# A change to a kernel

A Trainium2 kernel in raw Bass. Each change is traced through the code before it is run; then its result is given, and at the end why.

## The inputs

From the reference program:

~~~python
kernel_name = 'mk_adj_preln_d2_adj_r2_6bee4f'
~~~

The reference program's inputs, by name, type and shape:

~~~text
x: float32 [16, 512, 256]
adj: int32 [16, 512, 512]
L0_gnn_W1: float32 [256, 512]
L0_gnn_att_src1: float32 [4, 128]
L0_gnn_att_dst1: float32 [4, 128]
L0_gnn_b1: float32 [512]
L0_gnn_W2: float32 [512, 256]
L0_gnn_att_src2: float32 [1, 256]
L0_gnn_att_dst2: float32 [1, 256]
L0_gnn_b2: float32 [256]
L1_gnn_W: float32 [256, 256]
L1_gnn_a: float32 [512, 1]
~~~

## The kernel

This version passes the check below. Parts that the changes do not touch are left out, as marked.

~~~python
from contextlib import ExitStack
from typing import NamedTuple
import concourse.bass as bass
from concourse import mybir
P = 128
F32 = mybir.dt.float32
F32R = mybir.dt.float32r
BF16 = mybir.dt.bfloat16
I32 = mybir.dt.int32
ALU = mybir.AluOpType
ACT = mybir.ActivationFunctionType
AX = mybir.AxisListType
BATCHES = 16
NODES = 512
DIM = 256
HEADS = 4
HEAD_DIM = 128
WIDE = HEADS * HEAD_DIM
NC = NODES // P
KC = DIM // P
EPS = 1e-5
SETTLED = {"after": 1, "front": 10, "back": 12, "tail": 2}
SLOPE = 0.2
FALL = 1.0 - SLOPE
GRAPHS = {"after": -1, "front": 0, "back": 1, "tail": 2}
class Graph(NamedTuple):
    n: object
    half: object
    slot: int
# ... lines 30 to 32 left out
        self.looped = even is not None
# ... lines 34 to 40 left out
        self.after, self.front, self.back, self.tail = graph(-1), graph(0), graph(1), graph(2)
# ... lines 42 to 47 left out
class Ring:
    def __init__(self, *order):
        self.order = order
        self.of = {g: sum(c for _, graph, c in order if graph == g) for g in GRAPHS}
        assert sum(self.of.values()) % 2 == 0
    def before(self, s):
        n = count_before(s, self.of)
        return n, (self.of["after"] + self.of["back"]) % 2 if s.looped else n % 2
    def use(self, s, name, i=0):
        at = i
        for what, graph, count in self.order:
            if what == name:
                break
            if s.has(graph):
                at += count
        base, odd = self.before(s)
        return base + at, (odd + at) % 2
    def last(self, s, back):
        base, odd = self.before(s)
        return base - back, (odd + back) % 2
def older(use):
    return not isinstance(use, int) or use >= 2
TURN = Ring(("elu3", "back", 1), ("mask", "front", 2), ("elu0", "front", 1),
            ("hn2", "back", KC), ("elu1", "front", 1), ("hn1", "after", KC), ("elu2", "front", 1))
# ... lines 72 to 77 stand in the diff
def steps(engine, step):
    for t in range(-1, 2):
        step(Step(t))
    with engine.Fori(0, (BATCHES - 4) // 2) as i:
        for t in range(2):
            step(Step(t, i))
    for t in range(BATCHES - 2, BATCHES + 2):
        step(Step(t))
def gat_block(nc, x, adj, W1, src1, dst1, b1, W2, src2, dst2, b2, W3, a3, out):
    with ExitStack() as ctx:
        def sb(name, shape, dt=F32):
            return ctx.enter_context(nc.sbuf_tensor(name, shape, dt))
        def bank(name):
            return ctx.enter_context(nc.psum_tensor(name, [P, 512], F32))
        def sem(name):
            return ctx.enter_context(nc.semaphore(name))
        ident = sb("ident", [P, P])
# ... lines 95 to 110 stand in the diff
        count = [sb(f"count{s}", [P, NC]) for s in range(2)]
        keep = sb("keep", [P, NC])
        empty = sb("empty", [P, NC])
        class Norm:
            def __init__(self, name):
                self.halves = sb(f"halves_{name}", [P, NC, 6])
                self.stats = sb(f"stats_{name}", [P, NC, 2])
# ... lines 118 to 124 stand in the diff
                self.heads = heads
# ... lines 126 to 143 stand in the diff
        rz1 = sb("rz1", [P, 2 * HEADS, 2])
# ... lines 145 to 159 stand in the diff
        turn_b = [bank(f"turn{i}") for i in range(2)]
        proj_b = [bank(f"proj{i}") for i in range(2)]
        sums_b = [bank(f"sums{i}") for i in range(2)]
        rows_b = [bank(f"rows{i}") for i in range(2)]
# ... lines 164 to 175 stand in the diff
        mask_made = sem("mask_made")
        xb_made = sem("xb_made")
        var_made = [sem(f"var_made{i}") for i in range(2)]
# ... lines 179 to 184 stand in the diff
        prob_full = [sem(f"prob_full{i}") for i in range(3)]
        cols_made = [sem(f"cols_made{i}") for i in range(3)]
        diag_made = [sem(f"diag_made{i}") for i in range(3)]
        q_made = [sem(f"q_made{i}") for i in range(2)]
        split_made = [sem(f"split_made{i}") for i in range(3)]
        r_made = [sem(f"r_made{i}") for i in range(2)]
        y1_made = sem("y1_made")
        y2_made = sem("y2_made")
        y3_made = sem("y3_made")
        ez_made = sem("ez_made")
        elu_made = sem("elu_made")
        low_row_made = sem("low_row_made")
        expo_made = sem("expo_made")
        e3_made = sem("e3_made")
        rz3_made = sem("rz3_made")
        small_made = sem("small_made")
        out_made = sem("out_made")
        x_v = x.rearrange("b (c p) d -> b p c d", p=P)
        adj_v = adj.rearrange("b (c p) d -> b p c d", p=P)
        out_v = out.rearrange("b (c p) d -> b p c d", p=P)
        def spread(row):
            return row.to_broadcast([P, row.shape[1]])
        block = ctx.enter_context(nc.Block())
        @block.sync
# ... lines 209 to 248 stand in the diff
            nc.gpsimd.memset(half_power[:], -0.5)
            nc.gpsimd.memset(eps[:], EPS)
            nc.gpsimd.memset(ident[:], 0.0).then_inc(pool_settled, 1)
# ... lines 252 to 254 left out
                                    pattern=[[-1, P]], channel_multiplier=1).then_inc(pool_consts, 1)
            for lift in (0, 32):
                nc.gpsimd.affine_select(out=pick_f, in_=pick_f, compare_op=ALU.not_equal, fill=1.0, base=-lift,
# ... lines 258 to 263 stand in the diff
                                        ).then_inc(eps_added[which], 1)
# ... lines 265 to 271 stand in the diff
                        g, at = h // 2, h % 2 * HEAD_DIM
                        nc.gpsimd.tensor_tensor(
# ... lines 274 to 279 stand in the diff
                    if s.looped or s.tail.n > 0:
                        pool.wait_ge(out_stored, s.tail.n * 16)
                    nc.gpsimd.tensor_tensor(o[:], small[:], xb[s.tail.slot][:], ALU.add).then_inc(out_made, 1)
                if s.front:
                    if s.tail:
                        pool.wait_ge(out_made, s.tail.n + 1)
                    if not s.looped and s.t == 0:
                        pool.wait_ge(w_loaded, 16 * 8)
                    pool.wait_ge(x_loaded[s.front.slot], s.front.half * 16 + 16)
# ... lines 289 to 298 stand in the diff
            def from_proj(s, name, i, dst):
# ... lines 300 to 314 stand in the diff
                act.wait_ge(rows_free, use + 1)
                nc.scalar.activation(sc.r[:], sc.rel[:], ACT.Exp, scale=FALL)
                nc.scalar.activation(low, sc.rel[:], ACT.Exp, scale=SLOPE).then_inc(r_made[which], 1)
            def elu_exp(h, use):
# ... lines 319 to 328 stand in the diff
                nc.scalar.activation(small[:, 2 * a:2 * a + 2, :], sums_b[b][:].rearrange("p (c f) -> p c f", c=2),
                                     ACT.Copy, scale=SLOPE).then_inc(small_made, 1)
            def mask_turned(s, j):
                use, b = TURN.use(s, "mask", j)
                act.wait_ge(turn_full, use + 1)
                for k in range(2):
                    c = 2 * j + k
                    last = nc.scalar.activation(maskT[s.front.slot][:, c, :],
                                                turn_b[b][:].bitcast(BF16)[:, k * NODES:(k + 1) * NODES], ACT.Copy,
                                                accum_out=count[s.front.slot][:, c:c + 1])
# ... lines 339 to 348 stand in the diff
            def step(s):
                if s.front:
                    if s.looped or s.t != 0:
                        act.wait_ge(y1_made, s.front.n * HEADS)
                    proj1(s, 0)
                if s.tail:
                    use, b = ROWS.use(s, "q3")
                    act.wait_ge(rows_full, use + 1)
                    nc.scalar.activation(low_row[:], rows_b[b][:], ACT.Copy, scale=SLOPE).then_inc(low_row_made, 1)
# ... lines 358 to 385 left out
                if s.back:
                    from_proj(s, "proj2", 3, xl2[:, 3, :])
                if s.front:
                    mask_turned(s, 0)
                    mask_turned(s, 1)
                if s.back:
                    q_row(s, "2", 1, sc2)
# ... lines 393 to 403 stand in the diff
                    elu_exp(0, SUMS.use(s, "head0", 1)[0])
                    elu_turned(s, 0)
                    elu_exp(1, SUMS.use(s, "head1", 1)[0])
                if s.back:
                    relu_turned(s, "hn2", norm2)
                if s.front:
                    elu_turned(s, 1)
                if s.back:
                    for c in range(NC):
                        from_proj(s, "proj3", c, xl3[:, c, :])
                if s.front:
                    elu_exp(2, SUMS.use(s, "head2", 1)[0])
                if s.after:
                    relu_turned(s, "hn1", norm1)
                if s.front:
# ... lines 419 to 424 stand in the diff
            settled = [0]
            def settle(instruction):
                settled[0] = settled[0] + 1
                instruction.then_inc(dve_settled, 1)
                dve.wait_ge(dve_settled, settled[0])
            nc.vector.memset(minus_one[:], -1.0)
            nc.vector.memset(ones[:], 1.0)
            for sc in (sc1, sc2, sc3):
                nc.vector.memset(sc.cols[:], 0.0)
                nc.vector.memset(sc.diag[:], 0.0)
                nc.vector.memset(sc.split[:].bitcast(F32), 0.0)
            dve.wait_ge(pool_consts, 1)
            nc.vector.tensor_copy(ident_b[:], ident[:])
            prepared = [0]
            def weights_settle(instruction):
# ... lines 440 to 465 stand in the diff
                    last = nc.vector.bn_stats(norm.halves[:, c, :], src[:, c, :])
                settle(last)
            def moments(which, norm):
                for c in range(NC):
                    last = nc.vector.bn_aggr(norm.stats[:, c, :], norm.halves[:, c, :])
                last.then_inc(var_made[which], 1)
            def normalise(b, which, norm, src):
                dve.wait_ge(rstd_made[which], b.n + 1)
                for c in range(NC):
                    last = nc.vector.tensor_scalar(norm.out[:, c, :], src[:, c, :], norm.stats[:, c, 0:1],
                                                   norm.rstd[:, c:c + 1], ALU.subtract, ALU.mult)
                last.then_inc(hn_made[which], 1)
            def rows_of(s, b, name, which, sc):
                use, k = ROWS.use(s, "rows" + name)
                dve.wait_ge(rows_full, use + 1)
                h = sc.heads
# ... lines 482 to 504 stand in the diff
                dve.wait_ge(rows_full, use + 1)
                h = sc.heads
                nc.vector.tensor_tensor(sc.rel[:], sc.cols[:, :, 0:h],
                                        rows_b[k][:, None, 0:h].to_broadcast([P, NC, h]), ALU.add
                                        ).then_inc(rows_free, 1)
            def weights(s, b, name, i, which, sc, into, chunks=range(NC)):
                row, k = ROWS.use(s, name)
                if chunks[0] == 0:
                    dve.wait_ge(rows_full, row + 1)
# ... lines 514 to 518 left out
                if chunks[-1] == NC - 1:
                    nc.vector.engine_nop().then_inc(rows_free, 1)
            def head_weights(s, h, chunks=range(NC)):
                weights(s, s.front, f"q1_{h}", h, 0, sc1, prob1[h % 2], chunks)
            def head_out(h, uses):
                for a, (use, k) in enumerate(uses):
# ... lines 525 to 527 left out
                    for c in range(2):
                        last = nc.vector.scalar_tensor_tensor(
                            out=z1[h % 2][:, 2 * a + c, :], in0=S[:, c, 0:HEAD_DIM], scalar=rz1[:, 2 * h + a, c:c + 1],
                            in1=bias1[:, h * HEAD_DIM:(h + 1) * HEAD_DIM], op0=ALU.mult, op1=ALU.add)
                    last.then_inc(sums_free, 1)
            def elu_out(s, b, h):
                dve.wait_ge(ez_made, b.n * HEADS + (h + 1))
                if h == 2:
                    use, _ = TURN.use(s, "elu0")
                    dve.wait_ge(turn_full, use + 1)
                nc.vector.scalar_tensor_tensor(out=elu[h % 2][:], in0=ez[h % 2][:], scalar=1.0, in1=z1[h % 2][:],
                                               op0=ALU.min, op1=ALU.max).then_inc(elu_made, 1)
            def layer_out(s, c):
                use, k = SUMS.use(s, "sum2", c)
                dve.wait_ge(sums_full, use + 1)
                settle(nc.vector.reciprocal(rz2[:, c:c + 1], sums_b[k][:, DIM:DIM + 1]))
                if c == 0:
                    dve.wait_ge(xb_made, s.back.n + 1)
                x1 = xb[s.back.slot][:, c, :]
                nc.vector.scalar_tensor_tensor(out=x1, in0=sums_b[k][:, 0:DIM], scalar=rz2[:, c:c + 1],
                                               in1=x1, op0=ALU.mult, op1=ALU.add).then_inc(sums_free, 1)
            def weights3(s, c):
# ... lines 550 to 556 stand in the diff
            def leaky_sums(s, a):
                use, k = SUMS.use(s, "sum3", a)
# ... lines 559 to 562 left out
            def columns(s, name, n, src, sc):
                use, _ = PROJ.use(s, "proj" + name, n - 1)
                dve.wait_ge(proj_free, use + 1)
                if name == "1":
                    for g in range(2):
                        nc.vector.tensor_copy(sc.cols[:, :, 2 * g:2 * g + 2], src[:, :, g, 256:258])
                        last = nc.vector.tensor_copy(sc.cols[:, :, 32 + 2 * g:34 + 2 * g], src[:, :, g, 258:260])
                else:
                    nc.vector.tensor_copy(sc.cols[:, :, 0:1], src[:, :, DIM:DIM + 1])
                    last = nc.vector.tensor_copy(sc.cols[:, :, 32:33], src[:, :, DIM + 1:DIM + 2])
                last.then_inc(cols_made[int(name) - 1], 1)
            def step(s):
# ... lines 575 to 578 left out
                if s.tail:
                    use, k = ROWS.use(s, "shift3")
                    dve.wait_ge(rows_full, use + 1)
                    nc.vector.tensor_scalar(low_col[:], sc3.cols[:, :, 32], rows_b[k][:, 0:1], 0.0,
                                            ALU.subtract, ALU.max).then_inc(rows_free, 1)
                    dve.wait_ge(rows_free, use + 1)
                    nc.vector.tensor_scalar(keep[:], count[s.tail.slot][:], 1.0, None, ALU.min)
                    settle(nc.vector.tensor_scalar(low_col[:], low_col[:], -FALL, None, ALU.mult))
                    settle(nc.vector.tensor_scalar(empty[:], keep[:], -1.0, 1.0, ALU.mult, ALU.add))
                if s.back:
                    head_out(3, [SUMS.last(s, 2), SUMS.last(s, 1)])
                if s.tail:
# ... lines 591 to 597 stand in the diff
                if s.back:
                    elu_out(s, s.back, 3)
# ... lines 600 to 610 left out
                if s.front:
                    use, _ = TURN.use(s, "mask", 1)
                    dve.wait_ge(turn_full, use + 1)
                    for c in range(NC):
                        own = mask[s.front.slot][:, c, c * P:(c + 1) * P]
                        last = nc.vector.tensor_tensor(own, own, ident_b[:], ALU.max)
# ... lines 617 to 619 left out
                if s.after:
                    k = s.after.slot
                    dve.wait_ge(x_loaded[k], s.after.half * 16 + 16)
# ... lines 623 to 657 left out
                if s.back:
                    layer_out(s, 3)
                    use, _ = SUMS.use(s, "sum2", NC - 1)
# ... lines 661 to 668 left out
                if s.back:
                    normalise(s.back, 1, norm2, xb[s.back.slot])
# ... lines 671 to 673 left out
                if s.after:
                    normalise(s.after, 0, norm1, x_in[s.after.slot])
                if s.front:
# ... lines 677 to 684 stand in the diff
                    columns(s, "3", NC, xl3, sc3)
                    rows_of(s, s.back, "3", 2, sc3)
                    split(s.back, 2, sc3)
                assert s.looped or settled[0] - begun == sum(SETTLED[g] for g in SETTLED if s.has(g))
            steps(dve, step)
        @block.tensor
        def _(pe):
            def turn_bank(s, name, i=0):
                use, b = TURN.use(s, name, i)
                if older(use):
                    pe.wait_ge(turn_free, use - 1)
                return turn_b[b]
            def rows_bank(s, name):
# ... lines 698 to 700 left out
                return rows_b[b]
            def turn_nodes(s, b, name, which, norm):
                pe.wait_ge(hn_made[which], b.n + 1)
                for k in range(KC):
                    T = turn_bank(s, name, k)
# ... lines 706 to 718 stand in the diff
                R = rows_bank(s, "rows" + name)
                for c in range(NC):
                    last = nc.tensor.transpose(R[:, c * P:(c + 1) * P], sc.cols[:, c, :], ident[:])
                last.then_inc(rows_full, 1)
            def shift(s, b, name, which, sc):
                pe.wait_ge(diag_made[which], b.n + 1)
                R = rows_bank(s, "shift" + name)
                nc.tensor.matmul(R[:, 0:sc.heads], ones[:], sc.diag[:, 0:sc.heads], start=True, stop=True
                                 ).then_inc(rows_full, 1)
            def spread_row(s, b, name, i, which, sc):
                pe.wait_ge(split_made[which], b.n + 1)
                R = rows_bank(s, name)
                nc.tensor.matmul(R[:], pick[:, i, :], sc.split[:], start=True, stop=True).then_inc(rows_full, 1)
            def weigh(s, name, i, j, per_bank, which, weight, of, n, y, d):
                use, k = SUMS.use(s, name, i)
                if j == 0 and older(use):
                    pe.wait_ge(sums_free, use - 1)
                for c in range(NC):
                    if d == 0:
                        pe.wait_ge(prob_full[which], of + (c + 1))
                    last = nc.tensor.matmul(sums_b[k][:, j * n:(j + 1) * n], weight[:, c, d * P:(d + 1) * P], y(c),
                                            start=(c == 0), stop=(c == NC - 1))
                if j == per_bank - 1:
                    last.then_inc(sums_full, 1)
            def head(s, h, a):
                if a == 0:
                    pe.wait_ge(y1_made, s.front.n * HEADS + (h + 1))
# ... lines 746 to 748 left out
            def turn_elu(s, b, h):
                pe.wait_ge(elu_made, b.n * HEADS + (h + 1))
                T = turn_bank(s, f"elu{h}")
                for c in range(NC):
                    last = nc.tensor.transpose(T[:, c * P:(c + 1) * P], elu[h % 2][:, c, :], ident[:])
# ... lines 754 to 773 stand in the diff
                    proj1(s, 0)
# ... lines 775 to 785 stand in the diff
                        for k in range(2):
                            for c in range(NC):
                                at = k * NODES + c * P
                                last = nc.tensor.transpose(T[:, at:at + P],
                                                           mask[s.front.slot][:, c, (2 * j + k) * P:(2 * j + k + 1) * P],
                                                           ident_b[:])
# ... lines 792 to 801 stand in the diff
                    shift(s, s.front, "1", 0, sc1)
                if s.back:
                    proj2(s, 2)
# ... lines 805 to 808 left out
                if s.tail:
                    pe.wait_ge(y3_made, s.tail.n * NC + NC)
# ... lines 811 to 827 left out
                if s.back:
                    pe.wait_ge(y2_made, s.back.n * NC + NC)
# ... lines 830 to 841 left out
                    head(s, 2, 1)
                if s.back:
# ... lines 844 to 864 stand in the diff
        "L0_gnn_att_src2", "L0_gnn_att_dst2", "L0_gnn_b2", "L1_gnn_W", "L1_gnn_a"]
def kernel(**inputs):
# ... lines 867 to 880 left out
~~~

## The check

Each version is built for the chip and then run in the instruction-level simulator with its race detector on. The run must end, and the outputs must be finite and agree with the reference within bounds. A version can fail by a data race, a semaphore race, a deadlock, NaN or inf, wrong values, a read of memory that it has not written, or a refusal by the build. The simulator fills memory that was never written with NaN and refuses most reads of bytes that still belong to an earlier tile. The race detector takes semaphore waits and drains, with what follows from them, as order. Queue order serves between TensorE's matmuls and transposes, except in the row-tile case below; on another engine it does not order a compute instruction's write after an earlier compute instruction's read, whatever the distance. It also counts as data races, when nothing orders them, two engines on one PSUM bank and 32-partition quadrant, reads included; two matmuls from different row tiles of one tiling mode into one bank and quadrant; and two Pool instructions in which different Q7 cores both read or both write the same 16 partitions, the cores being counted from each operand's start partition. A wait on an engine's compute instruction covers its earlier compute instructions. Most reads of SBUF or PSUM bytes last written under another tensor's name are refused, padding included.

## Change 1, to the kernel above

~~~diff
--- before.py
+++ after.py
@@ -72,6 +72,8 @@
 PROJ = Ring(("proj1", "front", 2 * NC), ("proj2", "back", NC), ("proj3", "back", NC))
 SUMS = Ring(("sum3", "tail", 2), ("head0", "front", 2), ("sum2", "back", NC), ("head1", "front", 2),
             ("head2", "front", 2), ("head3", "front", 2))
+WHOLE = Ring(("elu3", "back", 1), ("elu0", "front", 1), ("hn2", "back", KC), ("elu1", "front", 1),
+             ("hn1", "after", KC), ("elu2", "front", 1))
 ROWS = Ring(("shift3", "tail", 1), ("q3", "tail", 1), ("rows1", "front", 1), ("shift1", "front", 1),
             ("q1_0", "front", 1), ("rows2", "back", 1), ("shift2", "back", 1), ("q2", "back", 1),
             ("q1_1", "front", 1), ("q1_2", "front", 1), ("q1_3", "front", 1), ("rows3", "back", 1))
@@ -95,16 +97,16 @@
         ident_b = sb("ident_b", [P, P], BF16)
         ones = sb("ones", [P, P])
         pick = sb("pick", [P, HEADS, P], F32R)
-        w1 = sb("w1", [P, KC, 2, 260])
-        w2 = sb("w2", [P, NC, DIM + 2])
-        w3 = sb("w3", [P, KC, DIM + 2])
+        w1 = [sb(f"w1_{i}", [P, KC, 2, 260], F32R) for i in range(2)]
+        w2 = [sb(f"w2_{i}", [P, HEADS, DIM + 2], F32R) for i in range(2)]
+        w3 = [sb(f"w3_{i}", [P, KC, DIM + 2], F32R) for i in range(2)]
         bias1 = sb("bias1", [P, WIDE])
         bias2 = sb("bias2", [P, DIM])
         minus_one = sb("minus_one", [P, 1])
         eps = sb("eps", [P, NC])
         half_power = sb("half_power", [P, NC])
         x_in = [sb(f"x_in{s}", [P, NC, DIM]) for s in range(2)]
-        adj_in = [sb(f"adj_in{s}", [P, NC, NODES], I32) for s in range(2)]
+        adj_in = sb("adj_in", [P, NC, NODES], I32)
         xb = [sb(f"xb{s}", [P, NC, DIM]) for s in range(2)]
         mask = [sb(f"mask{s}", [P, NC, NODES], BF16) for s in range(2)]
         maskT = [sb(f"maskT{s}", [P, NC, NODES], BF16) for s in range(2)]
@@ -118,7 +120,7 @@
                 self.var = sb(f"var_{name}", [P, NC])
                 self.rstd = sb(f"rstd_{name}", [P, NC])
                 self.out = sb(f"hn_{name}", [P, NC, DIM])
-                self.T = sb(f"hT_{name}", [P, KC, NODES])
+                self.T = [sb(f"hT_{name}_{i}", [P, KC, NODES], F32R) for i in range(2)]
         norm1, norm2 = Norm("1"), Norm("2")
         class Scores:
             def __init__(self, name, heads):
@@ -126,18 +128,17 @@
                 self.cols = sb(f"cols_{name}", [P, NC, P])
                 self.neg = sb(f"neg_{name}", [P, 1])
                 self.diag = sb(f"diag_{name}", [P, HEADS])
-                self.row = sb(f"row_{name}", [P, NODES])
-                self.q = sb(f"q_{name}", [P, NODES]) if name != "3" else None
+                self.at = {"1": 32, "2": 64, "3": 0}[name]
+                self.split_at = 0 if name == "3" else 32
                 self.split = sb(f"split_{name}", [P, NODES], F32R)
                 self.rel = sb(f"rel_{name}", [P, NC, heads])
                 self.r = sb(f"r_{name}", [P, NC, heads])
+        row = sb("row", [P, NODES])
         sc1, sc2, sc3 = Scores("1", HEADS), Scores("2", 1), Scores("3", 1)
         xl1 = sb("xl1", [P, NC, 2, 260])
         y1 = sb("y1", [P, NC, HEADS, HEAD_DIM + 1])
         xl2 = sb("xl2", [P, NC, DIM + 2])
-        y2 = sb("y2", [P, NC, DIM + 1])
         xl3 = sb("xl3", [P, NC, DIM + 2])
-        y3 = sb("y3", [P, NC, DIM])
         prob1 = [sb(f"prob1_{s}", [P, NC, NODES]) for s in range(2)]
         prob2 = sb("prob2", [P, NC, NODES])
         prob3 = sb("prob3", [P, NC, NODES])
@@ -145,15 +146,19 @@
         z1 = [sb(f"z1_{s}", [P, NC, HEAD_DIM]) for s in range(2)]
         ez = [sb(f"ez_{s}", [P, NC, HEAD_DIM]) for s in range(2)]
         elu = [sb(f"elu_{s}", [P, NC, HEAD_DIM]) for s in range(2)]
-        h2T = sb("h2T", [P, HEADS, NODES])
+        h2T = [sb(f"h2T_{i}", [P, HEADS, NODES], F32R) for i in range(2)]
+        whole = [sb(f"whole{i}", [P, NODES]) for i in range(2)]
         rz2 = sb("rz2", [P, NC])
         low_row = sb("low_row", [P, NODES])
         low_col = sb("low_col", [P, NC])
-        expo = sb("expo", [P, NC, NODES])
         z3 = sb("z3", [P, NC])
         rz3 = sb("rz3", [P, NC])
         small = sb("small", [P, NC, DIM])
         o = sb("o", [P, NC, DIM])
+        w1_whole = prob2[:].rearrange("p c n -> p (c n)")[:, 0:KC * 520].rearrange("p (k g f) -> p k g f", k=KC, g=2)
+        w2_whole = prob1[1][:].rearrange("p c n -> p (c n)")[:, 0:HEADS * (DIM + 2)].rearrange("p (k f) -> p k f", k=HEADS)
+        w3_whole = prob1[1][:].rearrange("p c n -> p (c n)")[:, HEADS * (DIM + 2):(HEADS + KC) * (DIM + 2)
+                                                            ].rearrange("p (k f) -> p k f", k=KC)
         att1 = o[:].rearrange("p c f -> p (c f)").rearrange("p (t n) -> p t n", t=2)
         att2, att3 = small[:, 0:2, :], small[:, 2:4, :]
         pick_f = low_row[:].rearrange("p (h m) -> p h m", h=HEADS)
@@ -164,12 +169,14 @@
         w1_loaded = sem("w1_loaded")
         w_loaded = sem("w_loaded")
         x_loaded = [sem(f"x_loaded{s}") for s in range(2)]
-        adj_loaded = [sem(f"adj_loaded{s}") for s in range(2)]
+        adj_loaded = sem("adj_loaded")
         out_stored = sem("out_stored")
         pool_consts = sem("pool_consts")
         w1_ready = sem("w1_ready")
         w_ready = sem("w_ready")
         w_settled = sem("w_settled")
+        hi_made = sem("hi_made")
+        features_split = sem("features_split")
         dve_settled = sem("dve_settled")
         pool_settled = sem("pool_settled")
         eps_added = [sem(f"eps_added{i}") for i in range(2)]
@@ -179,6 +186,7 @@
         rstd_made = [sem(f"rstd_made{i}") for i in range(2)]
         hn_made = [sem(f"hn_made{i}") for i in range(2)]
         turn_full, turn_free = sem("turn_full"), sem("turn_free")
+        lo_made = sem("lo_made")
         proj_full, proj_free = sem("proj_full"), sem("proj_free")
         sums_full, sums_free = sem("sums_full"), sem("sums_free")
         rows_full, rows_free = sem("rows_full"), sem("rows_free")
@@ -209,40 +217,33 @@
         def _(sp):
             sp.dma_start(x_in[0][:], x_v[0]).then_inc(x_loaded[0], 16)
             for g in range(2):
-                sp.dma_start(w1[:, :, g, 0:256], W1.rearrange("(c p) n -> p c n", p=P)[:, :, g * 256:g * 256 + 256]
+                sp.dma_start(w1_whole[:, :, g, 0:256], W1.rearrange("(c p) n -> p c n", p=P)[:, :, g * 256:g * 256 + 256]
                              ).then_inc(w1_loaded, 16)
             sp.dma_start(att1[:, 0, :], spread(src1.rearrange("(o h) f -> o (h f)", o=1))).then_inc(w1_loaded, 16)
             sp.dma_start(att1[:, 1, :], spread(dst1.rearrange("(o h) f -> o (h f)", o=1))).then_inc(w1_loaded, 16)
-            sp.dma_start(adj_in[0][:], adj_v[0]).then_inc(adj_loaded[0], 16)
-            sp.dma_start(w2[:, :, 0:DIM], W2.rearrange("(c p) n -> p c n", p=P)).then_inc(w_loaded, 16)
+            sp.dma_start(adj_in[:], adj_v[0]).then_inc(adj_loaded, 16)
+            sp.dma_start(w2_whole[:, :, 0:DIM], W2.rearrange("(c p) n -> p c n", p=P)).then_inc(w_loaded, 16)
             sp.dma_start(att2[:, 0, :], spread(src2)).then_inc(w_loaded, 16)
             sp.dma_start(att2[:, 1, :], spread(dst2)).then_inc(w_loaded, 16)
-            sp.dma_start(w3[:, :, 0:DIM], W3.rearrange("(c p) n -> p c n", p=P)).then_inc(w_loaded, 16)
+            sp.dma_start(w3_whole[:, :, 0:DIM], W3.rearrange("(c p) n -> p c n", p=P)).then_inc(w_loaded, 16)
             a3_v = a3.rearrange("(t f) o -> t (f o)", t=2)
             sp.dma_start(att3[:, 0, :], spread(a3_v[0:1, :])).then_inc(w_loaded, 16)
             sp.dma_start(att3[:, 1, :], spread(a3_v[1:2, :])).then_inc(w_loaded, 16)
             sp.dma_start(bias1[:], spread(b1.rearrange("(o n) -> o n", o=1))).then_inc(w_loaded, 16)
             sp.dma_start(bias2[:], spread(b2.rearrange("(o n) -> o n", o=1))).then_inc(w_loaded, 16)
             sp.dma_start(x_in[1][:], x_v[1]).then_inc(x_loaded[1], 16)
-            sp.dma_start(adj_in[1][:], adj_v[1]).then_inc(adj_loaded[1], 16)
-            def load(b):
-                sp.wait_ge(xb_made, b.n + 1)
-                sp.wait_ge(hn_made[0], b.n + 1)
-                sp.dma_start(x_in[b.slot][:], x_v[b.n + 2]).then_inc(x_loaded[b.slot], 16)
-                sp.wait_ge(mask_made, b.n + 1)
-                sp.dma_start(adj_in[b.slot][:], adj_v[b.n + 2]).then_inc(adj_loaded[b.slot], 16)
-            def store(n):
-                sp.wait_ge(out_made, n + 1)
-                sp.dma_start(out_v[n], o[:]).then_inc(out_stored, 16)
-            load(Graph(0, 0, 0))
-            with sp.Fori(0, (BATCHES - 4) // 2) as i:
-                load(Graph(i * 2 + 1, i, 1))
-                store(i * 2)
-                load(Graph(i * 2 + 2, i + 1, 0))
-                store(i * 2 + 1)
-            load(Graph(BATCHES - 3, 0, 1))
-            for n in range(BATCHES - 4, BATCHES):
-                store(n)
+            def step(s):
+                if s.front and s.after:
+                    sp.wait_ge(mask_made, s.front.n + 1)
+                    sp.dma_start(adj_in[:], adj_v[s.after.n]).then_inc(adj_loaded, 16)
+                if s.tail:
+                    sp.wait_ge(out_made, s.tail.n + 1)
+                    sp.dma_start(out_v[s.tail.n], o[:]).then_inc(out_stored, 16)
+                if s.front and (s.looped or s.t < BATCHES - 2):
+                    sp.wait_ge(xb_made, s.front.n + 1)
+                    sp.wait_ge(hn_made[0], s.front.n + 1)
+                    sp.dma_start(x_in[s.front.slot][:], x_v[s.front.n + 2]).then_inc(x_loaded[s.front.slot], 16)
+            steps(sp, step)
             sp.wait_ge(out_stored, 16 * BATCHES)
         @block.gpsimd
         def _(pool):
@@ -258,6 +259,13 @@
                                         pattern=[[-1, HEADS], [0, P]], channel_multiplier=1).then_inc(pool_settled, 1)
                 pool.wait_ge(pool_settled, 3 + lift // 32)
             nc.gpsimd.tensor_copy(pick[:], pick_f).then_inc(pool_consts, 1)
+            pool.wait_ge(hi_made, 1)
+            nc.gpsimd.tensor_tensor(w1[1][:, :, :, 0:256], w1_whole[:, :, :, 0:256],
+                                    w1[0][:, :, :, 0:256].bitcast(F32), ALU.subtract).then_inc(features_split, 1)
+            pool.wait_ge(hi_made, 2)
+            for w, w_whole in ((w2, w2_whole), (w3, w3_whole)):
+                nc.gpsimd.tensor_tensor(w[1][:, :, 0:DIM], w_whole[:, :, 0:DIM], w[0][:, :, 0:DIM].bitcast(F32),
+                                        ALU.subtract).then_inc(features_split, 1)
             def rstd(b, which, norm):
                 pool.wait_ge(var_made[which], b.n + 1)
                 nc.gpsimd.tensor_tensor(norm.var[:], norm.stats[:, :, 1], eps[:], ALU.add
@@ -265,7 +273,15 @@
                 pool.wait_ge(eps_added[which], b.n + 1)
                 nc.gpsimd.tensor_tensor(norm.rstd[:], norm.var[:], half_power[:], ALU.pow
                                         ).then_inc(rstd_made[which], 1)
+            def lesser(s, name, i, parts, at):
+                use, b = WHOLE.use(s, name, i)
+                turn, _ = TURN.use(s, name, i)
+                pool.wait_ge(turn_free, turn + 1)
+                nc.gpsimd.tensor_tensor(parts[1][:, at, :], whole[b][:], parts[0][:, at, :].bitcast(F32), ALU.subtract
+                                        ).then_inc(lo_made, 1)
             def step(s):
+                if s.back:
+                    lesser(s, "elu3", 0, h2T, 3)
                 if s.front:
                     pool.wait_ge(r_made[0], s.front.n + 1)
                     for h in range(HEADS):
@@ -274,6 +290,8 @@
                             y1[:, :, h, 0:HEAD_DIM], xl1[:, :, g, at:at + HEAD_DIM],
                             y1[:, :, h, HEAD_DIM:HEAD_DIM + 1].to_broadcast([P, NC, HEAD_DIM]), ALU.mult
                         ).then_inc(y1_made, 1)
+                if s.after:
+                    rstd(s.after, 0, norm1)
                 if s.tail:
                     use, _ = SUMS.use(s, "sum3", 1)
                     pool.wait_ge(sums_free, use + 1)
@@ -289,10 +307,19 @@
                     nc.gpsimd.tensor_tensor(xb[s.front.slot][:], x_in[s.front.slot][:],
                                             bias2[:, None, :].to_broadcast([P, NC, DIM]), ALU.add
                                             ).then_inc(xb_made, 1)
+                if s.front:
+                    lesser(s, "elu0", 0, h2T, 0)
+                if s.back:
+                    rstd(s.back, 1, norm2)
+                    for c in range(KC):
+                        lesser(s, "hn2", c, norm2.T, c)
+                if s.front:
+                    lesser(s, "elu1", 0, h2T, 1)
                 if s.after:
-                    rstd(s.after, 0, norm1)
-                if s.back:
-                    rstd(s.back, 1, norm2)
+                    for c in range(KC):
+                        lesser(s, "hn1", c, norm1.T, c)
+                if s.front:
+                    lesser(s, "elu2", 0, h2T, 2)
             steps(pool, step)
         @block.scalar
         def _(act):
@@ -300,15 +327,22 @@
                 use, b = PROJ.use(s, name, i)
                 act.wait_ge(proj_full, use + 1)
                 nc.scalar.copy(dst, proj_b[b][:, 0:dst.shape[-1]]).then_inc(proj_free, 1)
+            def split_turned(s, name, i, parts, at, function, bias):
+                use, b = TURN.use(s, name, i)
+                act.wait_ge(turn_full, use + 1)
+                nc.scalar.activation(parts[0][:, at, :], turn_b[b][:], function, bias=bias)
+                use, k = WHOLE.use(s, name, i)
+                if older(use):
+                    act.wait_ge(lo_made, use - 1)
+                nc.scalar.activation(whole[k][:], turn_b[b][:], function, bias=bias).then_inc(turn_free, 1)
             def relu_turned(s, name, norm):
                 for c in range(KC):
-                    use, b = TURN.use(s, name, c)
-                    act.wait_ge(turn_full, use + 1)
-                    nc.scalar.activation(norm.T[:, c, :], turn_b[b][:], ACT.Relu).then_inc(turn_free, 1)
+                    split_turned(s, name, c, norm.T, c, ACT.Relu, 0.0)
             def q_row(s, name, which, sc):
                 use, _ = ROWS.use(s, "rows" + name)
                 act.wait_ge(rows_free, use + 1)
-                nc.scalar.activation(sc.q[32:32 + sc.heads, :], sc.row[32:32 + sc.heads, :], ACT.Exp, scale=-FALL
+                q = row[sc.at:sc.at + sc.heads, :]
+                nc.scalar.activation(q, q, ACT.Exp, scale=-FALL
                                      ).then_inc(q_made[which], 1)
             def r_cols(s, name, which, sc, low):
                 use, _ = ROWS.use(s, "shift" + name)
@@ -319,10 +353,7 @@
                 act.wait_ge(sums_free, use + 1)
                 nc.scalar.activation(ez[h % 2][:], z1[h % 2][:], ACT.Exp, bias=minus_one[:]).then_inc(ez_made, 1)
             def elu_turned(s, h):
-                use, b = TURN.use(s, f"elu{h}")
-                act.wait_ge(turn_full, use + 1)
-                nc.scalar.activation(h2T[:, h, :], turn_b[b][:], ACT.Identity, bias=minus_one[:]
-                                     ).then_inc(turn_free, 1)
+                split_turned(s, f"elu{h}", 0, h2T, h, ACT.Identity, minus_one[:])
             def low_sums(s, a):
                 use, b = SUMS.use(s, "sum3", a)
                 act.wait_ge(sums_full, use + 1)
@@ -339,10 +370,10 @@
                 last.then_inc(turn_free, 1)
             def exps3(s, c):
                 act.wait_ge(expo_made, s.tail.n * NC + (c + 1))
-                nc.scalar.activation(expo[:, c, :], expo[:, c, :], ACT.Exp, scale=keep[:, c:c + 1]).then_inc(e3_made, 1)
+                nc.scalar.activation(prob3[:, c, :], prob3[:, c, :], ACT.Exp, scale=keep[:, c:c + 1]).then_inc(e3_made, 1)
             def scale3(s, c):
                 act.wait_ge(rz3_made, s.tail.n * NC + (c + 1))
-                nc.scalar.activation(y3[:, c, :], xl3[:, c, 0:DIM], ACT.Copy, scale=rz3[:, c:c + 1]).then_inc(y3_made, 1)
+                nc.scalar.activation(xl3[:, c, 0:DIM], xl3[:, c, 0:DIM], ACT.Copy, scale=rz3[:, c:c + 1]).then_inc(y3_made, 1)
             def proj1(s, c):
                 for g in range(2):
                     from_proj(s, "proj1", 2 * c + g, xl1[:, c, g, :])
@@ -393,11 +424,11 @@
                 if s.tail:
                     low_sums(s, 0)
                 if s.back:
-                    r_cols(s, "2", 1, sc2, y2[:, :, DIM:DIM + 1])
+                    r_cols(s, "2", 1, sc2, xl2[:, :, DIM:DIM + 1])
                     act.wait_ge(r_made[1], s.back.n + 1)
                     for c in range(NC):
-                        nc.scalar.activation(y2[:, c, 0:DIM], xl2[:, c, 0:DIM], ACT.Copy,
-                                             scale=y2[:, c, DIM:DIM + 1]).then_inc(y2_made, 1)
+                        nc.scalar.activation(xl2[:, c, 0:DIM], xl2[:, c, 0:DIM], ACT.Copy,
+                                             scale=xl2[:, c, DIM:DIM + 1]).then_inc(y2_made, 1)
                 if s.tail:
                     low_sums(s, 1)
                 if s.front:
@@ -419,6 +450,11 @@
                     elu_turned(s, 2)
             act.wait_ge(pool_consts, 1)
             nc.scalar.activation(rz2[:], eps[:], ACT.Exp)
+            act.wait_ge(w1_loaded, 16 * 4)
+            nc.scalar.copy(w1[0][:, :, :, 0:256], w1_whole[:, :, :, 0:256]).then_inc(hi_made, 1)
+            act.wait_ge(w_loaded, 16 * 8)
+            nc.scalar.copy(w2[0][:, :, 0:DIM], w2_whole[:, :, 0:DIM])
+            nc.scalar.copy(w3[0][:, :, 0:DIM], w3_whole[:, :, 0:DIM]).then_inc(hi_made, 1)
             steps(act, step)
         @block.vector
         def _(dve):
@@ -440,26 +476,30 @@
                 prepared[0] += 1
                 instruction.then_inc(w_settled, 1)
                 dve.wait_ge(w_settled, prepared[0])
+            def split_columns(parts, w_whole):
+                weights_settle(nc.vector.tensor_copy(parts[0], w_whole))
+                return nc.vector.tensor_tensor(parts[1], w_whole, parts[0].bitcast(F32), ALU.subtract)
             def prepare_w1():
                 dve.wait_ge(w1_loaded, 16 * 4)
                 for t in range(2):
                     for g in range(2):
-                        part = expo[:, 0:KC, 0:256]
+                        part = prob3[:, 0:KC, 0:256]
                         weights_settle(nc.vector.tensor_tensor(
-                            part, w1[:, :, g, 0:256],
+                            part, w1_whole[:, :, g, 0:256],
                             att1[:, t, None, g * 256:g * 256 + 256].to_broadcast([P, KC, 256]), ALU.mult))
-                        weights_settle(nc.vector.tensor_reduce(w1[:, :, g, 256 + 2 * t:258 + 2 * t],
+                        weights_settle(nc.vector.tensor_reduce(w1_whole[:, :, g, 256 + 2 * t:258 + 2 * t],
                                                                part.rearrange("p c (h f) -> p c h f", h=2),
                                                                AX.X, ALU.add))
-                nc.vector.engine_nop().then_inc(w1_ready, 1)
+                split_columns([w[:, :, :, 256:260] for w in w1], w1_whole[:, :, :, 256:260]).then_inc(w1_ready, 1)
             def prepare_w2_w3():
                 dve.wait_ge(w_loaded, 16 * 8)
-                for t in range(2):
-                    for w, att, n in ((w2, att2, NC), (w3, att3, KC)):
-                        part = expo[:, 0:n, 0:DIM]
-                        weights_settle(nc.vector.tensor_tensor(part, w[:, :, 0:DIM],
+                for w, w_whole, att, n in ((w2, w2_whole, att2, HEADS), (w3, w3_whole, att3, KC)):
+                    for t in range(2):
+                        part = prob3[:, 0:n, 0:DIM]
+                        weights_settle(nc.vector.tensor_tensor(part, w_whole[:, :, 0:DIM],
                                                                att[:, t, None, :].to_broadcast([P, n, DIM]), ALU.mult))
-                        weights_settle(nc.vector.tensor_reduce(w[:, :, DIM + t:DIM + t + 1], part, AX.X, ALU.add))
+                        weights_settle(nc.vector.tensor_reduce(w_whole[:, :, DIM + t:DIM + t + 1], part, AX.X, ALU.add))
+                    split_columns([half[:, :, DIM:DIM + 2] for half in w], w_whole[:, :, DIM:DIM + 2])
                 nc.vector.tensor_scalar(bias1[:], bias1[:], 1.0, None, ALU.add).then_inc(w_ready, 1)
             def half_moments(norm, src):
                 for c in range(NC):
@@ -482,23 +522,23 @@
                 settle(nc.vector.tensor_reduce(sc.neg[0:h, :], rows_b[k][0:h, :], AX.X, ALU.max, negate=True))
                 nc.vector.tensor_scalar(sc.diag[0:h, 0:h], ident[0:h, 0:h], sc.neg[0:h, :], None, ALU.mult
                                         ).then_inc(diag_made[which], 1)
+                mine = row[sc.at:sc.at + h, :]
                 if which < 2:
                     settle(nc.vector.tensor_copy(sc.neg[32:32 + h, :], sc.neg[0:h, :]))
-                    nc.vector.tensor_scalar(sc.row[32:32 + h, :], rows_b[k][32:32 + h, :], sc.neg[32:32 + h, :], 0.0,
+                    nc.vector.tensor_scalar(mine, rows_b[k][32:32 + h, :], sc.neg[32:32 + h, :], 0.0,
                                             ALU.subtract, ALU.max).then_inc(rows_free, 1)
                 else:
-                    nc.vector.tensor_scalar(sc.row[0:h, :], rows_b[k][0:h, :], sc.neg[0:h, :], None, ALU.add
+                    nc.vector.tensor_scalar(mine, rows_b[k][0:h, :], sc.neg[0:h, :], None, ALU.add
                                             ).then_inc(rows_free, 1)
                     dve.wait_ge(rows_free, use + 1)
             def split(b, which, sc):
                 h = sc.heads
                 if which < 2:
                     dve.wait_ge(q_made[which], b.n + 1)
-                    whole, hi, lo = sc.q, 32, 0
-                else:
-                    whole, hi, lo = sc.row, 0, 32
-                settle(nc.vector.tensor_copy(sc.split[hi:hi + h, :], whole[hi:hi + h, :]))
-                nc.vector.tensor_tensor(sc.split[lo:lo + h, :], whole[hi:hi + h, :], sc.split[hi:hi + h, :].bitcast(F32),
+                hi, lo = sc.split_at, 32 - sc.split_at
+                mine = row[sc.at:sc.at + h, :]
+                settle(nc.vector.tensor_copy(sc.split[hi:hi + h, :], mine))
+                nc.vector.tensor_tensor(sc.split[lo:lo + h, :], mine, sc.split[hi:hi + h, :].bitcast(F32),
                                         ALU.subtract).then_inc(split_made[which], 1)
             def shifted(s, name, sc):
                 use, k = ROWS.use(s, "shift" + name)
@@ -550,7 +590,7 @@
                 n = s.tail.n * NC + (c + 1)
                 dve.wait_ge(e3_made, n)
                 nc.vector.scalar_tensor_tensor(out=prob3[:, c, :], in0=maskT[s.tail.slot][:, c, :],
-                                               scalar=empty[:, c:c + 1], in1=expo[:, c, :], op0=ALU.max,
+                                               scalar=empty[:, c:c + 1], in1=prob3[:, c, :], op0=ALU.max,
                                                op1=ALU.mult, accum_out=z3[:, c:c + 1]).then_inc(prob_full[2], 1)
                 dve.wait_ge(prob_full[2], n)
                 nc.vector.reciprocal(rz3[:, c:c + 1], z3[:, c:c + 1]).then_inc(rz3_made, 1)
@@ -591,7 +631,7 @@
                     use, k = ROWS.use(s, "q3")
                     dve.wait_ge(low_row_made, s.tail.n + 1)
                     for c in range(NC):
-                        nc.vector.scalar_tensor_tensor(out=expo[:, c, :], in0=low_row[:], scalar=low_col[:, c:c + 1],
+                        nc.vector.scalar_tensor_tensor(out=prob3[:, c, :], in0=low_row[:], scalar=low_col[:, c:c + 1],
                                                        in1=rows_b[k][:], op0=ALU.add, op1=ALU.max
                                                        ).then_inc(expo_made, 1)
                     nc.vector.engine_nop().then_inc(rows_free, 1)
@@ -677,8 +717,8 @@
                     head_out(2, [SUMS.use(s, "head2", a) for a in range(2)])
                 if s.after:
                     k = s.after.slot
-                    dve.wait_ge(adj_loaded[k], s.after.half * 16 + 16)
-                    nc.vector.tensor_scalar(mask[k][:], adj_in[k][:], 0, None, ALU.is_gt).then_inc(mask_made, 1)
+                    dve.wait_ge(adj_loaded, s.after.n * 16 + 16)
+                    nc.vector.tensor_scalar(mask[k][:], adj_in[:], 0, None, ALU.is_gt).then_inc(mask_made, 1)
                 if s.front:
                     elu_out(s, s.front, 2)
                 if s.back:
@@ -706,13 +746,17 @@
                     for c in range(NC):
                         last = nc.tensor.transpose(T[:, c * P:(c + 1) * P], norm.out[:, c, k * P:(k + 1) * P], ident[:])
                     last.then_inc(turn_full, 1)
-            def project(s, name, i, lhs, w):
+            def project(s, name, i, parts, c, w, wait=None):
                 use, b = PROJ.use(s, name, i)
                 if older(use):
                     pe.wait_ge(proj_free, use - 1)
-                n = w[0].shape[-1]
-                for k in range(len(lhs)):
-                    last = nc.tensor.matmul(proj_b[b][:, 0:n], lhs[k], w[k], start=(k == 0), stop=(k == len(lhs) - 1))
+                n, depth = w[0][0].shape[-1], len(w[0])
+                for k in range(depth):
+                    if k == depth - 1 and wait:
+                        wait()
+                    for a, v in ((0, 0), (0, 1), (1, 0)):
+                        last = nc.tensor.matmul(proj_b[b][:, 0:n], parts[a][:, k, c * P:(c + 1) * P], w[v][k],
+                                                start=(k == 0 and a == 0 and v == 0), stop=(k == depth - 1 and a == 1))
                 last.then_inc(proj_full, 1)
             def rows(s, b, name, which, sc):
                 pe.wait_ge(cols_made[which], b.n + 1)
@@ -754,20 +798,23 @@
                 last.then_inc(turn_full, 1)
             def proj1(s, c):
                 for g in range(2):
-                    project(s, "proj1", 2 * c + g, [norm1.T[:, k, c * P:(c + 1) * P] for k in range(KC)],
-                            [w1[:, k, g, :] for k in range(KC)])
+                    project(s, "proj1", 2 * c + g, norm1.T, c, [[w[:, k, g, :] for k in range(KC)] for w in w1])
             def proj2(s, c):
-                project(s, "proj2", c, [h2T[:, k, c * P:(c + 1) * P] for k in range(HEADS)],
-                        [w2[:, k, :] for k in range(HEADS)])
+                def elu3_ready():
+                    use, _ = WHOLE.use(s, "elu3")
+                    pe.wait_ge(lo_made, use + 1)
+                project(s, "proj2", c, h2T, c, [[w[:, k, :] for k in range(HEADS)] for w in w2],
+                        elu3_ready if c == 0 else None)
             def sum2(s, d):
-                weigh(s, "sum2", d, 0, 1, 1, prob2, s.back.n * NC, DIM + 1, lambda c: y2[:, c, :], d)
+                weigh(s, "sum2", d, 0, 1, 1, prob2, s.back.n * NC, DIM + 1, lambda c: xl2[:, c, 0:DIM + 1], d)
             def sum3(s, d):
-                weigh(s, "sum3", d // 2, d % 2, 2, 2, prob3, s.tail.n * NC, DIM, lambda c: y3[:, c, :], d)
+                weigh(s, "sum3", d // 2, d % 2, 2, 2, prob3, s.tail.n * NC, DIM, lambda c: xl3[:, c, 0:DIM], d)
             def step(s):
                 if s.front:
-                    pe.wait_ge(turn_free, TURN.before(s)[0] - (1 if s.looped or s.t > 0 else 0))
+                    pe.wait_ge(lo_made, WHOLE.before(s)[0] - (1 if s.looped or s.t > 0 else 0))
                     if not s.looped and s.t == 0:
                         pe.wait_ge(w1_ready, 1)
+                        pe.wait_ge(features_split, 1)
                 if s.tail:
                     shift(s, s.tail, "3", 2, sc3)
                 if s.front:
@@ -775,11 +822,12 @@
                 if s.tail:
                     spread_row(s, s.tail, "q3", 0, 2, sc3)
                 if s.front:
-                    for c in range(1, NC):
-                        proj1(s, c)
+                    proj1(s, 1)
+                    proj1(s, 2)
                 if s.back:
                     turn_elu(s, s.back, 3)
                 if s.front:
+                    proj1(s, 3)
                     pe.wait_ge(mask_made, s.front.n + 1)
                     for j in range(2):
                         T = turn_bank(s, "mask", j)[:].bitcast(BF16)
@@ -792,10 +840,9 @@
                         last.then_inc(turn_full, 1)
                     rows(s, s.front, "1", 0, sc1)
                 if s.back:
-                    use, _ = TURN.use(s, "elu3")
-                    pe.wait_ge(turn_free, use + 1)
                     if not s.looped and s.t == 1:
                         pe.wait_ge(w_ready, 1)
+                        pe.wait_ge(features_split, 3)
                     proj2(s, 0)
                     proj2(s, 1)
                 if s.front:
@@ -844,21 +891,20 @@
                     turn_nodes(s, s.back, "hn2", 1, norm2)
                 if s.front:
                     turn_elu(s, s.front, 1)
-                if s.back:
-                    use, _ = TURN.use(s, "hn2", KC - 1)
-                    pe.wait_ge(turn_free, use + 1)
-                    for c in range(NC):
-                        project(s, "proj3", c, [norm2.T[:, k, c * P:(c + 1) * P] for k in range(KC)],
-                                [w3[:, k, :] for k in range(KC)])
                 if s.after:
                     turn_nodes(s, s.after, "hn1", 0, norm1)
                 if s.front:
                     head(s, 3, 0)
                 if s.back:
-                    rows(s, s.back, "3", 2, sc3)
+                    use, _ = WHOLE.use(s, "hn2", KC - 1)
+                    pe.wait_ge(lo_made, use + 1)
+                    for c in range(NC):
+                        project(s, "proj3", c, norm2.T, c, [[w[:, k, :] for k in range(KC)] for w in w3])
                 if s.front:
                     turn_elu(s, s.front, 2)
                     head(s, 3, 1)
+                if s.back:
+                    rows(s, s.back, "3", 2, sc3)
             pe.wait_ge(pool_consts, 2)
             steps(pe, step)
 _INS = ["x", "adj", "L0_gnn_W1", "L0_gnn_att_src1", "L0_gnn_att_dst1", "L0_gnn_b1", "L0_gnn_W2",
~~~

### Trace

1. Hunks in order.
 - A `WHOLE` ring over two `whole` buffers.
 - `w1`, `w2`, `w3`, `norm.T` and `h2T` become F32R hi/lo pairs, and `adj_in` becomes one buffer.
 - `sc.row`/`sc.q` become one `row` with `sc.at` 32/64/0 and `split_at` 32/32/0. `y2`, `y3` and `expo` go.
 - `w*_whole` views lie over `prob2` and `prob1[1]`.
 - New semaphores are `hi_made`, `features_split` and `lo_made`; `adj_loaded` becomes single.
 - SP is rewritten as `step`. Pool gains weight subtracts and `lesser`, and `rstd` moves. ACT gains `split_turned`, in-place `q`, `prob3`, `xl3` and `xl2`, and weight copies.
 - DVE gets `split_columns`, the new `rows_of`/`split`, `prob3` in place of `expo`, and a new `adj_loaded` wait.
 - PE `project` issues three products per k, waits on `lo_made`, and moves proj3 and rows3.

2. Space, bytes per partition. Added: w1 4160, w2 4128, w3 2064, two `T` 8192, `h2T` 8192, `whole` 4096, total 30832. Removed: `adj_in` 8192, rows and q 10240 less 2048 = 8192, `y2` 4112, `y3` 4096, `expo` 8192, total 32784. The net is 1952 bytes less, so space closes.

3. Do the weight views fit and have writers? `w1_whole` needs 2*520 = 1040 of the 2048 floats of `prob2`. `w2_whole` and `w3_whole` need 6*258 = 1548 of those of `prob1[1]`. DMA writes columns 0:256 and `tensor_reduce` writes the rest, both through views of the same tensor. ACT and Pool read only 0:256 while DVE writes 256 and up, so those ranges are disjoint.

4. Do all F32R weight bytes precede PE's first read? ACT's w1 hi copy gives `hi_made` 1; Pool waits for it, then gives `features_split` 1. DVE's `split_columns` gives `w1_ready`. PE waits for both at t=0. For w2 and w3, `hi_made` reaches 2, `features_split` reaches 3, and PE waits `features_split, 3` with `w_ready` at t=1. The `split_columns` for w2 and w3 are unwaited, but `w_ready` sits on a later DVE instruction and a wait covers earlier ones. Closed.

5. Is `prob1[1]` overwritten by head 1 of t=0 before Pool and ACT have read w2/w3? Pool's subtracts precede its `y1_made` increments, and ACT's copies precede `hi_made` 2, on which Pool waits. PE's `head` waits on `y1_made`. The exact DVE order of `prepare_w2_w3` and head 1 is in left-out lines, so nothing is concluded from it.

6. `WHOLE` counts: the per-graph totals are back 3, front 3, after 2, sum 8, which is even. Step -1 uses 0 and 1 for hn1. At t=0 elu0 is 2, elu1 is 3, hn1 is 4 and 5, elu2 is 6. Step 1 begins at 7 with elu3 in slot 1; the looped parity (2+3)%2 is 1 for a step congruent to t=0 in slot terms, with odd steps of the ring also starting odd because each full step adds 8. ACT's `lo_made >= use-1` means the user two back has been subtracted. PE at t=0 waits for 2. At t=1 it waits for 7-1 = 6, covering both hn1 parts and leaving elu2 for later. `elu3_ready` waits for 8, which covers elu2 and elu3. No cycle appears: Pool's `lesser` waits only on `turn_free`, given by ACT after its second bank read.

7. Does the one `adj_in` hold? At t=0 SP waits `mask_made >= 1`, given by DVE at t=-1, then loads adjacency 1, making `adj_loaded` 32. DVE at t=0 waits for 1*16+16 = 32. At t=14 adjacency 15 is loaded and DVE waits for 256. At t=15 there is no `after`. The x loads run from front 0 (x 2) to front 13 (x 15). Each in-flight adjacency is ordered after the previous one through `mask_made`. Closed.

8. In-place `xl2`: `columns` reads 256:258, and `r_cols` writes column 256 only after `rows_free` of shift2, a later DVE instruction. The `y2` scaling waits `r_made[1]`. PE reads 0:257 after `y2_made`. `xl3` scales 0:256 only, at the tail. In `weights3`, `prob3` as both `in1` and `out` is elementwise at the same positions, after `e3_made`. These close.

9. `row` puts scores 1 at partitions 32-35, scores 2 at 64, scores 3 at 0. The ranges are disjoint, so sharing the buffer makes no overlap. The start partitions are legal quadrants, and `rows_of` reads PSUM at 32 with a pointer scalar at 32 and writes at 64, so its output alone moves. ACT's in-place Exp has one tensor input.

10. Are the two inputs of the second instruction of `split` still in one quadrant? It is `nc.vector.tensor_tensor(sc.split[lo:lo + h, :], mine, sc.split[hi:hi + h, :].bitcast(F32), ALU.subtract)`.
 - Scores 1: `mine` starts at 32, `hi` = 32; they agree.
 - Scores 3: `mine` starts at 0, `hi` = 0; they agree.
 - Scores 2: `mine = row[64:65, :]` and `hi = split_at = 32`, so the inputs are SBUF partition 64 and SBUF partition 32. They differ.
 Before the change both inputs were `sc.q[32:33]` and `sc.split[32:33]`. The Trainium skill's VectorE page says that the compiler back end compares the start partitions of a `tensor_tensor`'s SBUF inputs and refuses the instruction (NCC_IBIR297) when they differ, and that such an instruction can hang the chip with a later one. The preceding `tensor_copy` has only one input and is not affected.

11. Is that instruction emitted at all? `rows_of` and `split` serve all three scores; `which < 2` in `split` covers scores 2, and PE's `spread_row` for `q2` needs `split_made[1]`. The printed code offers no other path producing it, and the operands are static, so the fault is there in every build.

12. Remaining legality: the three products per k use F32R for both operands, with widths 260 and 258, within one bank. `start` is on the first product and `stop` on the last, (1,0) at the final k. Pool reads only SBUF in `lesser`, `whole` and `parts`. These close.

13. Weighing: counts, space and lifetimes hold in the printed lines. The scores 2 subtract with inputs starting at 64 and 32 is static and is met before any simulation. The forecast is a refusal by the build.

Verdict before the run: the build refuses it (chance of passing: 14 in 100).

### Result

The version failed with a data race.

~~~text
RaceCondition: Single-core race (core 0)
READ(h2T_1) without proper synchronization with prior op WRITE(h2T_1) which is Pool instruction #32, but this READ is only synchronized with Pool instructions through #31.
Prior Instruction I-198 :  PL TensorTensor wait:S[turn_free]>=9 out=[dt.float32r@h2T_1_set+1024:[[2048, 128], [1, 512]]] in=[dt.float32@whole0_set:[[512, 128], [1, 512]], dt.float32@h2T_0_set+1024:[[2048, 128], [1, 512]]] op=AluOpType.subtract  update:S[lo_made]++1
Current Instruction I-3377 :  PE Matmult out=[dt.float32@proj0_set:[[512, 128], [1, 258]]] in=[dt.float32r@w2_0_set+516:[[1032, 128], [1, 258]], dt.float32r@h2T_1_set+1024:[[2048, 128], [1, 128]]] start_tensor_calc=False stop_tensor_calc=False tile_size=(128, 128) tile_position=(0, 0) 
~~~

## Trying a fix

The message sets a PE read of `h2T_1` at +1024 against Pool's write there, the `lesser` of `elu2`. Rows are 512 long, so +1024 is k = 2; `w2_0` at +516 is 2 * 258, the same k. In `proj2(s, 0)` the third product of each k reads `parts[1]`. The step's opening wait is for `WHOLE.before(s)[0] - 1`, 6 at t=1, while `elu2` of t=0 is use 6 and is done only at 7. `elu3_ready` waits for 8, but `project` calls it only at `depth - 1`, k = 3, after k = 2 has been read. The line `if k == depth - 1 and wait:` set this off; step 6 credited its wait with covering `elu2`. A repair can supply a wait for `WHOLE.before(s)[0]` ahead of `proj2(s, 0)`. Placed there, it leaves `proj1` free of `elu2`, keeps the late wait for `elu3`, and also covers the step without a front, which skips the opening wait.

~~~diff
--- before.py
+++ after.py
@@ -844,4 +844,5 @@
                         pe.wait_ge(w_ready, 1)
                         pe.wait_ge(features_split, 3)
+                    pe.wait_ge(lo_made, WHOLE.before(s)[0])
                     proj2(s, 0)
                     proj2(s, 1)
~~~

At t=1 the new wait is for 7, so every lower half but that of `elu3` is ordered before k = 0 to 2, and `elu3_ready` still orders k = 3. No cycle is added, since the later wait already needs one more of the same count. No space changes. The inputs at 64 and 32 of step 10 stay, as the build let them reach the simulator. Hazards of later steps, partly in left-out lines, may still have been hidden. Chance of passing: 85 in 100.

The patched version passed the check.

The run confirms that one wait for `WHOLE.before(s)[0]` clears the reported race, with nothing else behind it in this check; the patched version was not run on a chip. It cures the fault. It gives up some overlap: the products of k = 0 and 1 no longer run ahead of Pool's elu2 subtract. The inputs at 64 and 32 from step 10 remain a place to mend.

## Why change 1 failed

The deciding rule, from the check and the Trainium skill's overview, is that engines are ordered only by semaphores. ACT's increment of `turn_free` for `elu2` comes before Pool's subtract, so a wait for that increment does not order PE after the low part. A chip could read the low part before Pool has written it (not run). The earlier kernel had one `h2T`, written by ACT and guarded by `turn_free` at `use + 1` before `proj2`.

The trace in hindsight. Step 6 had the right numbers: PE waits for 6 at t=1, "leaving elu2 for later", and "`elu3_ready` waits for 8, which covers elu2 and elu3". It did not place that second wait among the products. Walking k from 0 to 3 for c = 0 would have shown the read at `lo_made` 6. Step 13's "counts, space and lifetimes hold in the printed lines" is therefore false: the low part of `elu2` was read without a wait that covers its write.

Steps 10, 11 and 13 found that the scores 2 subtract has SBUF inputs starting at 64 and 32, which is true, but step 13 forecast a refusal by the build from it, and the verdict gave 14 in 100 for passing. This check's build accepted it and the simulator ran. The refusal that step 10 took from the Trainium skill's VectorE page is the compiler back end's; the result shows only that this check's build did not refuse the instruction. The patched version keeps these operands; the page's hang, which needs a later exposed instruction sharing the quadrant, is not run.

To carry over. When a wait stands inside a loop of reads, list for each read which bytes it takes, the semaphore count that marks them written, and the count already waited for before that read.
